# A change to a kernel

A Trainium2 kernel in raw Bass. Each change is traced through the code before it is run; then its result is given, and at the end why.

## The inputs

From the reference program:

~~~python
kernel_name = 'mk_prb_d1_jaxref_r8_58ccf2'
_drawn_inputs = setup_inputs
def setup_inputs(seed: int=0):
    np.random.seed(seed)
    _w = jnp.asarray
    def _L0_attn_setup():
        import jax, jax.numpy as jnp
        import numpy as np
        B, S, D = (2, 256, 256)
        N_HEADS, N_KV_HEADS = (16, 4)
        HEAD_DIM = D // N_HEADS
        def _apply_rope(xh, positions):
            Dh = xh.shape[-1]
            half = Dh // 2
            freqs = 1.0 / 10000.0 ** (jnp.arange(half, dtype=jnp.float32) / half)
            angles = positions[:, None].astype(jnp.float32) * freqs[None, :]
            cos, sin = (jnp.cos(angles), jnp.sin(angles))
            xp = xh.reshape(*xh.shape[:-1], half, 2)
            x0, x1 = (xp[..., 0], xp[..., 1])
            r0 = x0 * cos - x1 * sin
            r1 = x0 * sin + x1 * cos
            return jnp.stack([r0, r1], axis=-1).reshape(xh.shape)
        key = jax.random.key(seed)
        ks = jax.random.split(key, 5)
        x = jax.random.normal(ks[0], (B, S, D), dtype=jnp.float32)
        W_q = jax.random.normal(ks[1], (D, D), dtype=jnp.float32) * 0.02
        W_k = jax.random.normal(ks[2], (D, N_KV_HEADS * HEAD_DIM), dtype=jnp.float32) * 0.02
        W_v = jax.random.normal(ks[3], (D, N_KV_HEADS * HEAD_DIM), dtype=jnp.float32) * 0.02
        W_o = jax.random.normal(ks[4], (D, D), dtype=jnp.float32) * 0.02
        return {'x': x, 'W_q': W_q, 'W_k': W_k, 'W_v': W_v, 'W_o': W_o}
    _L0_attn_in = _L0_attn_setup()
    def _L0_ffn_setup():
        import jax, jax.numpy as jnp
        import numpy as np
        NUM_EXPERTS = 8
        TOP_K = 2
        HIDDEN = 256
        INTER = 256
        SWIGLU_LIMIT = 7.0
        BATCH, SEQ = (4, 256)
        key = jax.random.key(seed)
        k0, k1, k2, k3, k4 = jax.random.split(key, 5)
        x = jax.random.normal(k0, (BATCH, SEQ, HIDDEN), jnp.float32)
        Wr = jax.random.normal(k1, (HIDDEN, NUM_EXPERTS), jnp.float32) * 0.02
        Wg = jax.random.normal(k2, (NUM_EXPERTS, HIDDEN, INTER), jnp.float32) * 0.02
        Wu = jax.random.normal(k3, (NUM_EXPERTS, HIDDEN, INTER), jnp.float32) * 0.02
        Wd = jax.random.normal(k4, (NUM_EXPERTS, INTER, HIDDEN), jnp.float32) * 0.02
        return {'hidden_states': x, 'Wr': Wr, 'Wg': Wg, 'Wu': Wu, 'Wd': Wd}
    _L0_ffn_in = _L0_ffn_setup()
    _d = {'L0_attn_x': _L0_attn_in['x'], 'L0_attn_W_q': _L0_attn_in['W_q'], 'L0_attn_W_k': _L0_attn_in['W_k'], 'L0_attn_W_v': _L0_attn_in['W_v'], 'L0_attn_W_o': _L0_attn_in['W_o'], 'L0_ffn_Wr': _L0_ffn_in['Wr'], 'L0_ffn_Wg': _L0_ffn_in['Wg'], 'L0_ffn_Wu': _L0_ffn_in['Wu'], 'L0_ffn_Wd': _L0_ffn_in['Wd']}
    _x0 = _d['L0_attn_x']
    _d['L0_attn_x'] = jax.random.normal(jax.random.fold_in(jax.random.key(seed), 1), (2, 1024, 256), dtype=_x0.dtype)
    del _x0
    return _d
def setup_inputs(seed=0):
    import zlib
    import numpy as np
    out = dict(_drawn_inputs(seed))
    spreads = {}
    factors = {'L0_attn_W_q': 8.0,
     'L0_attn_W_k': 8.0,
     'L0_attn_W_v': 8.0,
     'L0_attn_W_o': 8.0,
     'L0_ffn_Wr': 5.458,
     'L0_ffn_Wg': 4.736,
     'L0_ffn_Wu': 4.683,
     'L0_ffn_Wd': 4.686}
    for name, (base, spread) in spreads.items():
        noise = np.random.default_rng([zlib.crc32(name.encode()), seed]).standard_normal(out[name].shape)
        drawn = base * np.exp(spread * noise) if base else spread * noise
        out[name] = jnp.asarray(drawn.astype(out[name].dtype))
    for name, factor in factors.items():
        out[name] = (out[name] * factor).astype(out[name].dtype)
    return out
~~~

## The kernel

This version passes the check below. Parts that the changes do not touch are left out, as marked.

~~~python
import math
from contextlib import ExitStack
import numpy as np
import concourse.bass as bass
from concourse import mybir
F32 = mybir.dt.float32
F32R = mybir.dt.float32r
BF16 = mybir.dt.bfloat16
I32 = mybir.dt.int32
U32 = mybir.dt.uint32
ALU = mybir.AluOpType
ACT = mybir.ActivationFunctionType
X_AXIS = mybir.AxisListType.X
P = 128
HD = 16
# ... lines 16 to 18 left out
def build(nc, x, w_q, w_k, w_v, w_o, w_r, w_g, w_u, w_d, cos_t, sin_t, out):
    B, S, D = x.shape
    C = D // P
    NH = w_q.shape[1] // HD
    KV = w_k.shape[1] // HD
    R = NH // KV
    E, _, F = w_g.shape
    NT = B * S // P
    ST_T = S // P
    G = B * KV
    HALF = S // 2
    KT = S // P
    QT = HALF // P
    TB = 4
    STACK = 4 * HD
    QUART = HALF // 2
    KCOLS = HALF + QUART
    SLOTS = 2 * NT + E - 1
    STEPS = R // 2 * QT
# ... lines 38 to 43 stand in the diff
    out_t = out.rearrange("b (t p) d -> p (b t) d", p=P)
    q_hl = nc.dram_tensor("q_hl", [B, NH, 2 * HD, S], F32, kind="Internal").ap()
    k_st = nc.dram_tensor("k_st", [B, KV, STACK, 2, KCOLS], F32, kind="Internal").ap()
    xn_d = nc.dram_tensor("xn_d", [NT * P, D], F32, kind="Internal").ap()
    rows_out = nc.dram_tensor("rows_out", [SLOTS * P, D], F32, kind="Internal").ap()
    with ExitStack() as ctx:
        def sb(name, shape, dt=F32):
            return ctx.enter_context(nc.sbuf_tensor(name, shape, dt))
        def sem(name):
            return ctx.enter_context(nc.semaphore(name))
        big = sb("big", [P, E * C * 3 * F])
        wgu = big[:, 0:E * C * 2 * F].rearrange("p (e c n) -> p e c n", e=E, c=C)
        wdn = big[:, E * C * 2 * F:].rearrange("p (e c n) -> p e c n", e=E, c=C)
        KC = KV // 2
        attn_t = big[:, 0:KC * B * S].rearrange("p (c t) -> p c t", c=KC)
        probs = [big[:, KC * B * S + i * R * HALF:KC * B * S + (i + 1) * R * HALF]
                 .rearrange("p (r q) -> p r q", r=R) for i in range(2)]
        xs = sb("xs", [P, NT, D])
# ... lines 62 to 68 stand in the diff
        rope_a = [sb(f"rope_a{m}", [P, KCOLS]) for m in range(3)]
        rope_b = [sb(f"rope_b{m}", [P, HALF]) for m in range(3)]
        rope_hi = [sb(f"rope_hi{m}", [P, KCOLS], F32R) for m in range(3)]
        rope_low = sb("rope_low", [P, 3, KCOLS], F32R)
        rope_lo = [rope_low[:, m, :] for m in range(3)]
        stats = [sb(f"stats{h}", [P, TB, 6]) for h in range(2)]
        mean_var = [sb(f"mean_var{h}", [P, TB, 2]) for h in range(2)]
        std = [sb(f"std{h}", [P, TB]) for h in range(2)]
        rstd = [sb(f"rstd{h}", [P, TB]) for h in range(2)]
        neg_shift = [sb(f"neg_shift{h}", [P, TB]) for h in range(2)]
# ... lines 79 to 93 stand in the diff
        sums = sb("sums", [P, E, 2 * NT])
        totals = sb("totals", [P, E, 2 * NT])
        limit = sb("limit", [P, E, NT])
        over = sb("over", [P, E, NT])
# ... lines 98 to 104 stand in the diff
        slot_ei = sb("slot_ei", [P, SLOTS], I32)
# ... lines 106 to 116 stand in the diff
        def in_spare(n, width):
            return spare[:, n * width:(n + 1) * width]
        rows = [in_spare(i, D) for i in range(4)]
        rows_t = [in_spare(4 + i, D).rearrange("p (c n) -> p c n", c=C) for i in range(2)]
        act_g = [in_spare(6 + i, F) for i in range(2)]
        act_h = [in_spare(8 + i, F) for i in range(2)]
        act_t = [in_spare(10 + i, F).rearrange("p (c n) -> p c n", c=C) for i in range(2)]
# ... lines 124 to 131 left out
        ones_r = sb("ones_r", [P, P], F32R)
        v_st = [sb(f"v_st{p}", [P, KT, 32]) for p in range(2)]
        mx = [sb(f"mx{h}", [P, R * QT, 2]) for h in range(2)]
        neg_mx = sb("neg_mx", [P, R * QT])
        m_split = sb("m_split", [P, 32], F32R)
        m_turned = [sb(f"m_turned{h}", [P, 32]) for h in range(2)]
        rden = sb("rden", [P, HALF // 32])
# ... lines 139 to 147 stand in the diff
        def half_bank(i):
            return bank[i // 2][:, 512 * (i % 2):512 * (i % 2) + 512]
# ... lines 150 to 162 stand in the diff
        o_ps = half_bank(7)
        wo_ps = mx_ps
        def side(o, s):
            return o.rearrange("p (n d) -> p n d", d=32)[:, :, HD * s:HD * (s + 1)]
        x_loaded = [sem(f"x_loaded{k}") for k in range(4)]
        small_loaded = sem("small_loaded")
        wo_loaded = sem("wo_loaded")
        experts_loaded = sem("experts_loaded")
        xn_stored = sem("xn_stored")
        pool_made = sem("pool_made")
# ... lines 173 to 177 left out
        xn_ready = sem("xn_ready")
# ... lines 179 to 181 left out
        vr_taken = sem("vr_taken")
        pj_ready = sem("pj_ready")
        pj_copied = sem("pj_copied")
# ... lines 185 to 191 left out
        route = sem("route")
        choices_ready = sem("choices_ready")
        counts_ready = sem("counts_ready")
# ... lines 195 to 200 left out
        in_row_ready = sem("in_row_ready")
        inverse_ready = sem("inverse_ready")
        tokens_ready = sem("tokens_ready")
# ... lines 204 to 241 left out
        BLOCKS = 2 * B
        PARTS = [(k, 2) for k in range(BLOCKS - 1)] + [(k, m) for k in range(BLOCKS) for m in range(2)] + [(BLOCKS - 1, 2)]
        NP = len(PARTS)
        VECTOR_COS = (3, 5, 7)
        AHEAD = 2
        def part_rows(q):
            return P if PARTS[q][1] < 2 else KV * HD
        def part_cols(q):
            return HALF if PARTS[q][1] < 2 else KCOLS
        def vector_cos(q):
            return PARTS[q][0] == BLOCKS - 1 or q in VECTOR_COS
        def projected(k, m):
            if k == BLOCKS - 1:
                return pj_ps[k][m]
            return xn_t[k][:, m, :] if m < 2 else rope_hi[k][:, 0:HALF].bitcast(F32)
# ... lines 257 to 276 left out
        def _(sp):
            for k in range(2 * B):
                sp.dma_start(xs[:, k * TB:(k + 1) * TB, :], xt[:, k * TB:(k + 1) * TB, :]).then_inc(x_loaded[k], 16)
            wo_rows = w_o.rearrange("(r c s d) n -> r s d c n", r=R, s=2, d=HD)
            with sp.Fori(0, E) as e:
                for c in range(C):
# ... lines 283 to 285 left out
            for r in range(R):
                for s in range(2):
                    sp.dma_start(wo_s[32 * r + HD * s:32 * r + HD * (s + 1), :, :], wo_rows[r, s]).then_inc(wo_loaded, 16)
            def store_part(q):
# ... lines 290 to 297 left out
                else:
                    for j, half in enumerate((rope_hi, rope_hi, rope_lo, rope_lo)):
                        sp.dma_start(k_st[b, :, HD * j:HD * (j + 1), k % 2, :],
                                     half[n][0:KV * HD, :].bitcast(F32)).then_inc(done, 16)
# ... lines 302 to 310 left out
            def load_q(g, h, i, heads=(0, 1)):
                b, kv = g // KV, g % KV
                src = q_hl[b].rearrange("(r k) d q -> k d r q", k=KV)[kv][:, :, h * HALF:(h + 1) * HALF]
                for s in heads:
                    for j in range(2):
                        rows_from = STACK * s + 2 * HD * j
                        sp.dma_start(qs[i][rows_from:rows_from + 2 * HD, :, :].bitcast(F32),
                                     src[:, s::2, :]).then_inc(q_loaded[i], 16)
            def load_ka(g, p):
                src = k_st[g // KV, g % KV]
                sp.dma_start(ka[p][0:STACK, :, :].bitcast(F32), src[:, :, QUART:KCOLS]).then_inc(ka_loaded[p], 16)
                sp.dma_start(ka[p][STACK:P, :, :].bitcast(F32), src[:, :, 0:HALF]).then_inc(ka_loaded[p], 16)
            def load_kb(g, p):
                src = k_st[g // KV, g % KV]
# ... lines 325 to 367 left out
            for t in range(NT):
                sp.wait_ge(fin_ready, t + 1)
                sp.dma_start(out_t[:, t, :], fin[t % 4]).then_inc(stored[t % 4], 16)
            for i in range(4):
                sp.wait_ge(stored[i], 16 * NT // 4)
        @block.gpsimd
# ... lines 374 to 397 stand in the diff
            pool.memset(starts[:, 0:1], 0.0).then_inc(pool_made, 1)
            pool.iota(partition_no[:, :], pattern=[[0, 1]], base=0, channel_multiplier=1,
                      allow_small_or_imprecise_dtypes=True).then_inc(pool_made, 1)
# ... lines 401 to 407 stand in the diff
            for m in mx:
                pool.memset(m[:, 0:STEPS, 1:2], -FAR).then_inc(stacks_padded, 1)
            pool.sem_inc(o_t_free, 2)
            def gather_rows(t):
                pool.indirect_dma_start(
                    out=rows[t % 4], out_offset=None, in_=xn_d[:, :],
                    in_offset=bass.IndirectOffsetOnAxis(ap=token_of[:, t:t + 1], axis=0)).then_inc(rows_loaded[t % 4], 16)
            def times_cos(q):
                (k, m), n, rows_q = PARTS[q], q % 3, part_rows(q)
                if not vector_cos(q):
                    pool.wait_ge(pj_copied, 3 * k + m + 1)
                    if q >= 3:
                        pool.wait_ge(hi_ready, q - 2)
                        pool.wait_ge(lo_ready, q - 2)
                    pool.tensor_tensor(rope_a[n][0:rows_q, 0:HALF], projected(k, m)[0:rows_q, :],
                                       cos_s[0:rows_q, k % 2 * HALF:(k % 2 + 1) * HALF], ALU.mult).then_inc(cos_done, 1)
            def times_sin(q):
                (k, m), n, rows_q = PARTS[q], q % 3, part_rows(q)
                pool.wait_ge(swapped, q + 1)
                pool.tensor_tensor(rope_b[n][0:rows_q, :], rope_b[n][0:rows_q, :],
# ... lines 428 to 440 stand in the diff
                q = t - 4 + AHEAD
                if q < NP:
                    if q >= 3:
                        times_cos(q)
                    times_sin(q)
            def stage_v(g, p):
                pool.tensor_copy(v_st[p][:, :, 0:HD],
                                 v_all[:, (g // KV) * ST_T:(g // KV + 1) * ST_T, (g % KV) * HD:(g % KV + 1) * HD]).then_inc(v_staged, 1)
            pool.wait_ge(vr_taken, 4 * B)
# ... lines 450 to 454 left out
            def mix_tile(t):
# ... lines 456 to 465 left out
                pool.tensor_tensor(y_got[0][:, :], y_got[0][:, :], y_got[1][:, :], ALU.add).then_inc(mix, 1)
                pool.wait_ge(mix, 4 * t + 3)
                pool.tensor_tensor(xs[:, t, :], xs[:, t, :], y_got[0][:, :], ALU.add).then_inc(mix, 1)
                pool.wait_ge(mix, 4 * t + 4)
            MIX_UNITS = 12
            for u in range(2 * G - 1):
# ... lines 472 to 475 left out
                pool.tensor_tensor(side(o_n[h], g % 2), side(o_q, 0),
                                   rden[:, :].unsqueeze(2).to_broadcast([P, HALF // 32, HD]), ALU.mult).then_inc(divided, 1)
# ... lines 478 to 480 left out
                if g % 2 and g < G - 1:
                    pool.wait_ge(attn_ready, g + h)
                    q0 = g // KV * S + h * HALF
                    pool.tensor_copy(attn_t[:, g % KV // 2, q0:q0 + HALF], o_t[h]).then_inc(o_t_free, 1)
                if h and g < G - 2:
                    pool.wait_ge(products_done, 2 * KT * (g + 1))
                    stage_v(g + 2, g % 2)
        @block.scalar
        def _(act):
# ... lines 490 to 496 stand in the diff
            act.dma_start(sin_s[:, :], sin_t).then_inc(small_loaded, 16)
            def copy_columns(k):
                for c in range(C):
                    act.wait_ge(tr_ready, C * k + c + 1)
                    act.activation(xn_t[k][:, c, :], tr_ps[c], ACT.Copy).then_inc(xn_t_ready, 1)
# ... lines 502 to 508 stand in the diff
                act.wait_ge(shift_ready, k + 1)
                for j in range(TB // 2, TB):
                    last = act.activation(xn[:, k * TB + j, :], xs[:, k * TB + j, :], ACT.Identity,
                                          bias=neg_shift[k % 2][:, j:j + 1], scale=rstd[k % 2][:, j:j + 1])
                last.then_inc(xn_ready, 1)
                if k:
                    copy_columns(k - 1)
# ... lines 516 to 528 stand in the diff
                if q >= 3:
                    act.wait_ge(qk_stored[n], stored_before(q))
                act.activation(rope_hi[n][0:rows_q, 0:part_cols(q)], rope_a[n][0:rows_q, 0:part_cols(q)],
                               ACT.Copy).then_inc(hi_ready, 1)
            def take_gain(v, k):
                act.wait_ge(mx_scored, scored(v, 4 * k))
                act.activation(gain[k % 2], max_bank(v, 4 * k), ACT.Relu).then_inc(gain_ready, 1)
# ... lines 536 to 555 left out
            for q in range(AHEAD - 1):
                high_part(q)
            for t in range(NP):
                expert(t, t % 2, first=t == 0)
                if t + AHEAD - 1 < NP:
                    high_part(t + AHEAD - 1)
# ... lines 562 to 566 left out
            def exps(u, first=False, ahead=True):
                for kt in range(KT):
# ... lines 569 to 571 left out
                    for j in range(2):
                        act.wait_ge(st_ready, 2 * s + j + 1)
                        act.activation(probs[kt % 2][:, 2 * j:2 * j + 2, :].rearrange("p r q -> p (r q)"),
                                       st_ps[j][:, :], ACT.Exp, scale=1.0 / math.sqrt(HD)).then_inc(exp_done, 1)
# ... lines 576 to 581 left out
        def _(dve):
            dve.sem_inc(o_free, 1)
            for b in range(B):
                for h in range(2):
                    k = 2 * b + h
                    t0 = b * ST_T + h * TB
                    N_LN = 2
# ... lines 589 to 601 stand in the diff
                    dve.wait_ge(stats_ready, k + 1)
                    nc.vector.scalar_tensor_tensor(neg_shift[h][:, :], mean_var[h][:, :, 0], -1.0, rstd[h][:, :],
                                                   ALU.mult, ALU.mult).then_inc(shift_ready, 1)
                    for j in range(TB // 2):
                        last = nc.vector.tensor_scalar(xn[:, t0 + j, :], xs[:, t0 + j, :], mean_var[h][:, j, 0:1],
                                                       rstd[h][:, j:j + 1], ALU.subtract, ALU.mult)
                    last.then_inc(xn_ready, 1)
            for b in range(B):
                for h in range(2):
# ... lines 611 to 625 stand in the diff
                link(nc.vector.tensor_reduce(top[:, k, :], lg[:, :, :], X_AXIS, ALU.max))
                link(nc.vector.tensor_tensor(cand[:, :, :], lg[:, :, :],
                                             top[:, k, :].unsqueeze(2).to_broadcast([P, NT, E]), ALU.is_ge))
                link(nc.vector.scalar_tensor_tensor(cand[:, :, :], cand[:, :, :], -float(E), numbers,
                                                    ALU.mult, ALU.add))
                link(nc.vector.tensor_reduce(choice[:, k, :], cand[:, :, :], X_AXIS, ALU.min))
                link(nc.vector.tensor_tensor(onehot[:, k, :, :], cand[:, :, :],
                                             choice[:, k, :].unsqueeze(2).to_broadcast([P, NT, E]), ALU.is_equal))
            pick(logits, 0)
            link(nc.vector.scalar_tensor_tensor(logits2[:, :, :], onehot[:, 0, :, :], -FAR, logits[:, :, :],
                                                ALU.mult, ALU.add))
            pick(logits2, 1)
            nc.vector.engine_nop().then_inc(choices_ready, 1)
            nc.vector.tensor_tensor(gate_t[:, 0, :], top[:, 1, :], top[:, 0, :], ALU.subtract).then_inc(diff_ready, 1)
            flat = "p e n -> p (e n)"
            sums_flat, totals_flat = sums[:, :, :].rearrange(flat), totals[:, :, :].rearrange(flat)
            dve.wait_ge(counts_ready, 1)
            link(nc.vector.tensor_tensor_scan(sums_flat, within[:, :, :].rearrange(flat), total_ps, 0.0, ALU.mult, ALU.add))
            link(nc.vector.tensor_tensor(over[:, :, :], sums[:, :, 2 * NT - 1:].to_broadcast([P, E, NT]),
                                         limit[:, :, :], ALU.is_gt))
# ... lines 646 to 651 stand in the diff
            link(nc.vector.tensor_tensor(totals[:, :, :], totals[:, :, :],
                                         onehot[:, :, :, :].rearrange("p k t e -> p e (k t)"), ALU.mult))
            link(nc.vector.reduce_sum(place[:, :], totals[:, :, :].rearrange("p e n -> p n e"), axis=X_AXIS))
# ... lines 655 to 675 stand in the diff
                    dve.wait_ge(cos_done, q)
                    dve.wait_ge(sin_done, q)
                    added = nc.vector.tensor_tensor(rope_a[n][0:rows_q, 0:HALF], rope_a[n][0:rows_q, 0:HALF],
                                                    rope_b[n][0:rows_q, :], ALU.add)
                    if PARTS[q - 1][1] < 2:
                        added.then_inc(rope_done, 1)
                    else:
# ... lines 683 to 686 left out
            def rope_step(q):
# ... lines 688 to 696 left out
                if q < NP:
                    (k, m), n, rows_q = PARTS[q], q % 3, part_rows(q)
                    if k < BLOCKS - 1:
                        dve.wait_ge(pj_copied, 3 * k + m + 1)
# ... lines 701 to 703 left out
                        dve.wait_ge(rope_done, q - 2)
                    nc.vector.stream_shuffle(rope_b[n][0:rows_q, :], projected(k, m)[0:rows_q, :],
                                             [d ^ 1 for d in range(32)]).then_inc(swapped, 1)
                    if vector_cos(q):
                        dve.wait_ge(hi_ready, q - 2)
                        dve.wait_ge(lo_ready, q - 2)
                        nc.vector.tensor_tensor(rope_a[n][0:rows_q, 0:HALF], projected(k, m)[0:rows_q, :],
# ... lines 711 to 717 stand in the diff
            nc.vector.tensor_scalar(slot_ei[:, :], slot_e[:, :], float(E - 1), None, ALU.min).then_inc(experts_known, 1)
            rope_step(0)
            dve.wait_ge(gate_exp, 1)
            link(nc.vector.tensor_scalar(gate_t[:, 2, :], gate_t[:, 1, :], 1.0, None, ALU.add))
            link(nc.vector.reciprocal(gate[:, 0, :], gate_t[:, 2, :]))
            nc.vector.tensor_tensor(gate[:, 1, :], gate_t[:, 1, :], gate[:, 0, :], ALU.mult).then_inc(gates_ready, 1)
            for q in range(1, AHEAD):
# ... lines 725 to 730 left out
            def take_b(v, h, k):
# ... lines 732 to 736 left out
                nc.vector.tensor_tensor_reduce(larger, max_bank(v, i + 1), gain[k % 2], scale=1.0, scalar=-FAR,
                                               op0=ALU.add, op1=ALU.max,
# ... lines 739 to 778 left out
            for t in range(NP):
# ... lines 780 to 782 left out
                rope_sum(t + AHEAD)
                rope_step(t + AHEAD)
# ... lines 785 to 799 left out
            def invert_sums(u):
                dve.wait_ge(o_free, u + 2)
                nc.vector.reciprocal(rden[:, :], o_q.rearrange("p (n d) -> p n d", d=32)[:, :, HD]).then_inc(rden_ready, 1)
# ... lines 803 to 830 left out
            def finish(n):
                for t in out_tiles(n):
# ... lines 833 to 835 left out
                    nc.vector.tensor_tensor(fin[t % 4], wo_ps[t % 3][:, 0:D], xs[:, t, :], ALU.add).then_inc(fin_ready, 1)
# ... lines 837 to 841 left out
            nc.vector.transpose(attn_t[:, KC - 1, (B - 1) * S:(B - 1) * S + HALF], o_n[0]).then_inc(attn_ready, 1)
# ... lines 843 to 846 left out
            nc.vector.tensor_tensor(side(o_n[1], 1), side(o_q, 0),
                                    rden[:, :].unsqueeze(2).to_broadcast([P, HALF // 32, HD]), ALU.mult).then_inc(divided, 1)
            dve.wait_ge(divided, u + 2)
            nc.vector.transpose(attn_t[:, KC - 1, (B - 1) * S + HALF:B * S], o_n[1]).then_inc(attn_ready, 1)
            finish(2)
        @block.tensor
# ... lines 853 to 858 stand in the diff
                    if k:
                        pe.wait_ge(xn_t_ready, C * (k - 1) + c + 1)
                    for j in range(TB):
                        last = nc.tensor.transpose(tr_ps[c][:, j * P:(j + 1) * P],
# ... lines 863 to 876 stand in the diff
                for m in parts:
                    rows_m = (P, P, KV * HD)[m]
                    if k >= 2:
                        pe.wait_ge(pj_copied, 3 * (k - 2) + m + 1)
                    for c in range(C):
                        last = mm(pj_ps[k][m][0:rows_m, :], wqk[:, c, m * P:m * P + rows_m], xn_t[k][:, c, :],
                                  start=(c == 0), stop=(c == C - 1))
                    last.then_inc(pj_ready, 1)
            pe.wait_ge(vr_taken, 4 * B)
# ... lines 886 to 897 stand in the diff
                    pe.wait_ge(in_row_ready, n // 8 + 1)
# ... lines 899 to 905 stand in the diff
                    pe.wait_ge(mx_taken, taken(v, 3 * k - 1))
                low, high = max_bank(v, i), max_bank(v, i + 1)
                mm(low.rearrange("p (c n) -> p c n", c=2), qs[q][0:STACK, j, rows], ka[p][0:STACK, :, QUART:HALF],
                   start=True, stop=True).then_inc(mx_scored, 1)
                mm(high.rearrange("p (c n) -> p c n", c=2), qs[q][STACK:P, j, rows], ka[p][STACK:P, :, 0:QUART],
                   start=True, stop=True).then_inc(mx_scored, 1)
            def score_high(v, q, p, k, waited=False):
# ... lines 913 to 915 left out
                mm(max_bank(v, i).rearrange("p (c n) -> p c n", c=2), qs[q][STACK:P, j, rows], ka[p][STACK:P, :, QUART:HALF],
                   start=True, stop=True).then_inc(mx_scored, 1)
            def score_low(v, q, p, k):
                i, j, rows = 4 * k + 3, k // QT, slice(k % QT * P, (k % QT + 1) * P)
                pe.wait_ge(gain_ready, STEPS * v + k + 1)
                mm(max_bank(v, i).rearrange("p (c n) -> p c n", c=2), qs[q][0:STACK, j, rows], ka[p][0:STACK, :, 0:QUART],
# ... lines 922 to 941 left out
            def to_columns(t, i):
                for c in range(C):
                    last = nc.tensor.transpose(xt_ps[i % 2][:, c * P:(c + 1) * P], rows[i][:, c * P:(c + 1) * P], ident[:, :])
                last.then_inc(xt_ready, 1)
            def gate_up(t, i):
                e = expert_of(i)
                pe.wait_ge(rows_t_ready, t + 1)
                for c in range(C):
                    last = mm(gu_ps[i % 2][:, :], rows_t[i % 2][:, c, :], wgu[:, e, c, :], start=(c == 0), stop=(c == C - 1))
                last.then_inc(gu_ready, 1)
            def act_columns(t, i, reused=True):
# ... lines 953 to 955 left out
                for c in range(C):
                    last = nc.tensor.transpose(ht_ps[i % 2][:, c * P:(c + 1) * P], act_h[i % 2][:, c * P:(c + 1) * P], ident[:, :])
                last.then_inc(ht_ready, 1)
            def down(t, i, reused, y=None):
# ... lines 960 to 963 left out
                for c in range(C):
                    last = mm(y_ps[i % 2] if y is None else y, act_t[i % 2][:, c, :], wdn[:, e, c, :], start=(c == 0), stop=(c == C - 1))
                last.then_inc(y_ready, 1)
            def expert(t, i, loads, first=False, last=False, beside=()):
# ... lines 968 to 970 left out
                products(beside[0:1])
                gate_up(t, i)
                if not last:
                    load_expert(t + 1, (i + 1) % 4)
                if not first:
                    act_columns(t - 1, i - 1, not isinstance(t, int) or t >= 2)
# ... lines 977 to 982 stand in the diff
            pe.wait_ge(experts_known, 1)
# ... lines 984 to 989 stand in the diff
            pe.wait_ge(stacks_padded, 5)
            for t in range(NP, SLOTS):
                if t == SLOTS - SHARED:
                    pe.wait_ge(ka_loaded[0], 32)
                expert(t, t % 4, 16 * ((t + 1) // 4 + 1), last=t == SLOTS - 1, beside=shared_with(t))
            act_columns(SLOTS - 1, (SLOTS - 1) % 4)
            down(SLOTS - 2, (SLOTS - 2) % 4, True)
            down(SLOTS - 1, (SLOTS - 1) % 4, False, last_y_ps)
            def scores(q, v, p, kt, s, j, banks=None, parts=(0, 1)):
# ... lines 999 to 1004 left out
                if kt % 2 == 0:
                    for i in parts:
                        mm(out[i], ones_r[half[i], :], ms[v][half[i], j, :], start=True, stop=False)
                for i in parts:
                    if i == 1 and banks is not None:
                        pe.wait_ge(mx_taken, banks)
                    last = mm(out[i], kb[p][half[i], kt // QT, keys], qs[q][half[i], j, :], start=False, stop=True, skip_group_check=kt % 2 == 1)
                if parts[-1] == 1:
                    last.then_inc(st_ready, 1)
            def values(p, kt, s, u, columns=slice(0, HALF)):
# ... lines 1015 to 1018 left out
                for r in range(R):
                    last = mm(o_ps[32 * r:32 * (r + 1), columns], v_st[p][:, key_block(kt), :], probs[kt % 2][:, r, columns],
# ... lines 1021 to 1037 left out
            def project_tile(t, chunks):
                for c in chunks:
# ... lines 1040 to 1050 left out
                    last = mm(wo_ps[t % 3][:, 0:D], attn_t[:, c, t * P:(t + 1) * P], wo_s[:, c, :],
# ... lines 1052 to 1101 left out
def rope_tables(seq):
    half = HD // 2
    freqs = (np.float32(1.0) / np.power(np.float32(10000.0), np.arange(half, dtype=np.float32) / np.float32(half))).astype(np.float32)
    angles = np.arange(seq, dtype=np.float32)[:, None] * freqs[None, :]
    dims = np.arange(P) % HD
# ... lines 1107 to 1112 left out
def kernel(**inputs):
# ... lines 1114 to 1117 left out
    seq = arrays["in_L0_attn_x"].shape[1]
    arrays["rope_cos"], arrays["rope_sin"] = rope_tables(seq)
    args = [nc.dram_tensor(n, a.shape, F32, kind="ExternalInput").ap() for n, a in arrays.items()]
    out = nc.dram_tensor("out", arrays["in_L0_attn_x"].shape, F32, kind="ExternalOutput").ap()
# ... lines 1122 to 1124 left out
~~~

## The check

Each version is built for the chip and then run in the instruction-level simulator with its race detector on. The run must end, and the outputs must be finite and agree with the reference within bounds. A version can fail by a data race, a semaphore race, a deadlock, NaN or inf, wrong values, a read of memory that it has not written, or a refusal by the build. The simulator fills memory that was never written with NaN and refuses most reads of bytes that still belong to an earlier tile. The race detector takes semaphore waits and drains, with what follows from them, as order. Queue order serves between TensorE's matmuls and transposes, except in the row-tile case below; on another engine it does not order a compute instruction's write after an earlier compute instruction's read, whatever the distance. It also counts as data races, when nothing orders them, two engines on one PSUM bank and 32-partition quadrant, reads included; two matmuls from different row tiles of one tiling mode into one bank and quadrant; and two Pool instructions in which different Q7 cores both read or both write the same 16 partitions, the cores being counted from each operand's start partition. A wait on an engine's compute instruction covers its earlier compute instructions. Most reads of SBUF or PSUM bytes last written under another tensor's name are refused, padding included.

## Change 1, to the kernel above

~~~diff
--- before.py
+++ after.py
@@ -38,6 +38,7 @@
     NI = 4 * STEPS
     NTAKEN = 3 * STEPS
     NV = KV * HD + E
+    SW = SLOTS + SLOTS % 2
     assert C == 2 and R == 4 and KT == 8 and QT == 4 and E == 8 and HALF == 512 and F == 256
     assert B == 2 and TB * P == HALF
     xt = x.rearrange("b (t p) d -> p (b t) d", p=P)
@@ -62,7 +63,7 @@
         xn = sb("xn", [P, NT, D])
         xn_t = [sb(f"xn_t{k}", [P, C, HALF]) for k in range(2 * B)]
         wqk = sb("wqk", [P, C, (NH + KV) * HD])
-        wvr = sb("wvr", [P, C, KV * HD + E])
+        wvr = sb("wvr", [P, C, P])
         wo_s = sb("wo_s", [P, KV // 2, D])
         cos_s = sb("cos_s", [P, S])
         sin_s = sb("sin_s", [P, S])
@@ -79,15 +80,16 @@
         eps = sb("eps", [P, 1])
         v_all = sb("v_all", [P, NT, KV * HD])
         ident = sb("ident", [P, P])
-        earlier = sb("earlier", [P, P])
-        ones = sb("ones", [P, P])
+        earlier = sb("earlier", [P, P], BF16)
+        ones = sb("ones", [P, E])
+        ones_b = sb("ones_b", [P, P], BF16)
         logits = sb("logits", [P, NT, E])
         logits2 = sb("logits2", [P, NT, E])
         expert_no = sb("expert_no", [P, 2 * NT, E])
         cand = sb("cand", [P, NT, E])
         top = sb("top", [P, 2, NT])
         choice = sb("choice", [P, 2, NT])
-        onehot = sb("onehot", [P, 2, NT, E])
+        onehot = sb("onehot", [P, 2, NT, E], BF16)
         gate = sb("gate", [P, 2, NT])
         gate_t = sb("gate_t", [P, 3, NT])
         within = sb("within", [P, E, 2 * NT])
@@ -98,7 +100,7 @@
         n_tiles = sb("n_tiles", [P, E])
         ends = sb("ends", [P, E])
         starts = sb("starts", [P, E])
-        slot_row = sb("slot_row", [P, SLOTS])
+        slot_row = sb("slot_row", [P, SW], BF16)
         slot_no = sb("slot_no", [P, SLOTS, E])
         slot_ge = sb("slot_ge", [P, SLOTS, E])
         slot_e = sb("slot_e", [P, SLOTS])
@@ -106,11 +108,11 @@
         place = sb("place", [P, 2 * NT])
         place_i = sb("place_i", [P, 2 * NT], U32)
         place_parts = [sb(f"place_part{i}", [P, 2 * NT], U32) for i in range(2)]
-        place_tile = sb("place_tile", [P, 2 * NT])
-        place_row = sb("place_row", [P, 2 * NT])
-        tile_first = sb("tile_first", [P, 2 * NT])
+        place_tile = sb("place_tile", [P, 2 * NT, 2], BF16)
+        place_row = sb("place_row", [P, 2 * NT, 2], BF16)
+        tile_first = sb("tile_first", [P, 2 * NT, 2], BF16)
         partition_no = sb("partition_no", [P, 1])
-        row_no = sb("row_no", [P, P])
+        row_no = sb("row_no", [P, P], BF16)
         token_of = sb("token_of", [P, SLOTS], U32)
         token_part = sb("token_part", [P, SLOTS])
         spare = xn[:, :, :].rearrange("p t d -> p (t d)")
@@ -139,9 +141,9 @@
         gain = [xn_t[0][:, i, :] for i in range(2)]
         larger = xn_t[1][:, 0, :]
         in_row = spare.bitcast(BF16)[:, 0:2 * NT * P].rearrange("p (n w) -> p n w", w=P)
-        in_tile = rope_low[:, :, :].rearrange("p m q -> p (m q)").bitcast(BF16)[:, 0:2 * NT * 2 * SLOTS].rearrange(
-            "p (n s w) -> p n s w", s=2, w=SLOTS)
-        hot_tile = spare.bitcast(BF16)[:, 2 * NT * P:2 * NT * (P + SLOTS)].rearrange("p (n w) -> p n w", w=SLOTS)
+        in_tile = rope_low[:, :, :].rearrange("p m q -> p (m q)").bitcast(BF16)[:, 0:2 * NT * 2 * SW].rearrange(
+            "p (n s w) -> p n s w", s=2, w=SW)
+        hot_tile = spare.bitcast(BF16)[:, 2 * NT * P:2 * NT * (P + SW)].rearrange("p (n w) -> p n w", w=SW)
         y_got = [rope_a[0][:, k * D:(k + 1) * D] for k in range(2)]
         fin = [rope_a[1 + i // 2][:, i % 2 * D:(i % 2 + 1) * D] for i in range(4)]
         bank = [ctx.enter_context(nc.psum_tensor(f"bank{i}", [P, 1024], F32)) for i in range(4)]
@@ -150,13 +152,14 @@
         tr_ps = [half_bank(0), half_bank(1)]
         vr_ps = [half_bank(2 + k) for k in range(4)]
         pj_ps = [[half_bank(i) for i in ((4, 5, 6) if k % 2 else (0, 1, 3))] for k in range(2 * B)]
-        inverse_ps = half_bank(2)[:, 0:2 * SLOTS]
+        inverse_ps = half_bank(2)[:, 0:2 * SW]
         rank_ps = half_bank(7)[:, 0:2 * NT * E]
         total_ps = half_bank(7)[:, 2 * NT * E:4 * NT * E]
         xt_ps = [half_bank(0)[:, i * D:(i + 1) * D] for i in range(2)]
         ht_ps = [half_bank(1)[:, i * F:(i + 1) * F] for i in range(2)]
         gu_ps = [half_bank(2), half_bank(3)]
         y_ps = [half_bank(7)[:, i * D:(i + 1) * D] for i in range(2)]
+        idle_ps = half_bank(7)[:, 0:P]
         last_y_ps = gu_ps[SLOTS % 2][:, 0:D]
         st_ps = [bank[0], bank[1]]
         mx_ps = [half_bank(4), half_bank(5), half_bank(6)]
@@ -374,24 +377,26 @@
         def _(pool):
             pool.memset(ident[:, :], 0.0).then_inc(pool_made, 1)
             pool.memset(earlier[:, :], 0.0).then_inc(pool_made, 1)
-            pool.memset(ones[:, :], 1.0).then_inc(pool_made, 1)
+            pool.memset(ones_b[:, :], 1.0).then_inc(pool_made, 1)
             pool.wait_ge(pool_made, 3)
             pool.affine_select(out=ident[:, :], in_=ident[:, :], compare_op=ALU.not_equal, fill=1.0,
                                base=0, pattern=[[-1, P]], channel_multiplier=1).then_inc(pool_made, 1)
             pool.affine_select(out=earlier[:, :], in_=earlier[:, :], compare_op=ALU.is_gt, fill=-1.0,
                                base=0, pattern=[[1, P]], channel_multiplier=-1).then_inc(pool_made, 1)
+            pool.memset(ones[:, :], 1.0).then_inc(pool_made, 1)
             pool.memset(eps[:, :], LN_EPS).then_inc(pool_made, 1)
+            pool.memset(wvr[:, :, NV:], 0.0).then_inc(pool_made, 1)
             pool.iota(expert_no[:, :, :], pattern=[[0, 2 * NT], [1, E]], base=0, channel_multiplier=0,
                       allow_small_or_imprecise_dtypes=True).then_inc(pool_made, 1)
             pool.iota(limit[:, :, :], pattern=[[0, E], [P, NT]], base=0, channel_multiplier=0,
                       allow_small_or_imprecise_dtypes=True).then_inc(pool_made, 1)
             pool.iota(slot_no[:, :, :], pattern=[[1, SLOTS], [0, E]], base=0, channel_multiplier=0,
                       allow_small_or_imprecise_dtypes=True).then_inc(pool_made, 1)
-            pool.iota(tile_first[:, :], pattern=[[0, 2], [P, NT]], base=0, channel_multiplier=0,
+            pool.iota(tile_first[:, :, :], pattern=[[0, 2], [P, NT], [0, 2]], base=0, channel_multiplier=0,
                       allow_small_or_imprecise_dtypes=True).then_inc(pool_made, 1)
             pool.iota(row_no[:, :], pattern=[[1, P]], base=0, channel_multiplier=0,
                       allow_small_or_imprecise_dtypes=True).then_inc(pool_made, 1)
-            pool.iota(slot_row[:, :], pattern=[[1, SLOTS]], base=0, channel_multiplier=0,
+            pool.iota(slot_row[:, :], pattern=[[1, SW]], base=0, channel_multiplier=0,
                       allow_small_or_imprecise_dtypes=True).then_inc(pool_made, 1)
             pool.memset(within[:, :, 1:], 1.0).then_inc(pool_made, 1)
             pool.memset(within[:, :, 0:1], 0.0).then_inc(pool_made, 1)
@@ -401,7 +406,7 @@
             for p in range(2):
                 pool.memset(v_st[p][:, :, HD + 1:], 0.0).then_inc(pool_made, 1)
                 pool.memset(v_st[p][:, :, HD:HD + 1], 1.0).then_inc(pool_made, 1)
-            pool.wait_ge(pool_made, 20)
+            pool.wait_ge(pool_made, 22)
             for m in ms:
                 pool.memset(m[:, :, :].bitcast(F32), 0.0).then_inc(stacks_padded, 1)
             pool.memset(ones_r[:, :].bitcast(F32), 1.0).then_inc(stacks_padded, 1)
@@ -428,13 +433,14 @@
                                    sin_s[0:rows_q, k % 2 * HALF:(k % 2 + 1) * HALF], ALU.mult).then_inc(sin_done, 1)
             pool.wait_ge(small_loaded, 16 * 6)
             pool.wait_ge(xn_stored, 16 * 2 * B)
+            times_cos(0)
             pool.wait_ge(tokens_ready, 1)
             for t in range(4):
                 gather_rows(t)
-                if t:
-                    times_cos(t - 1)
-                if 0 < t <= AHEAD:
-                    times_sin(t - 1)
+            times_sin(0)
+            times_cos(1)
+            times_sin(1)
+            times_cos(2)
             for t in range(4, SLOTS):
                 pool.wait_ge(xt_ready, t - 3)
                 gather_rows(t)
@@ -490,7 +496,7 @@
             def by_chunk(w):
                 return w.rearrange("(c p) n -> p c n", p=P)
             act.dma_start(wvr[:, :, 0:KV * HD], by_chunk(w_v)).then_inc(small_loaded, 16)
-            act.dma_start(wvr[:, :, KV * HD:], by_chunk(w_r)).then_inc(small_loaded, 16)
+            act.dma_start(wvr[:, :, KV * HD:NV], by_chunk(w_r)).then_inc(small_loaded, 16)
             act.dma_start(wqk[:, :, 0:NH * HD], by_chunk(w_q)).then_inc(small_loaded, 16)
             act.dma_start(wqk[:, :, NH * HD:], by_chunk(w_k)).then_inc(small_loaded, 16)
             act.dma_start(cos_s[:, :], cos_t).then_inc(small_loaded, 16)
@@ -502,7 +508,7 @@
                 act.wait_ge(xn_ready, 2 * (k + 1))
                 act.dma_start(xn_d[k * TB * P:(k + 1) * TB * P, :].rearrange("(t p) d -> p t d", p=P),
                               xn[:, k * TB:(k + 1) * TB, :]).then_inc(xn_stored, 16)
-            act.wait_ge(pool_made, 6)
+            act.wait_ge(pool_made, 7)
             for k in range(2 * B):
                 act.wait_ge(stats_ready, k + 1)
                 act.activation(std[k % 2][:, :], mean_var[k % 2][:, :, 1], ACT.Sqrt, bias=eps[:, 0:1]).then_inc(std_ready, 1)
@@ -516,13 +522,16 @@
             copy_columns(2 * B - 1)
             act.wait_ge(diff_ready, 1)
             act.activation(gate_t[:, 1, :], gate_t[:, 0, :], ACT.Exp).then_inc(gate_exp, 1)
-            for k in range(BLOCKS - 1):
+            def copy_projected(k):
                 act.wait_ge(pj_ready, 3 * (k + 1))
                 for m in range(3):
                     rows_m = (P, P, KV * HD)[m]
                     act.activation(projected(k, m)[0:rows_m, :], pj_ps[k][m][0:rows_m, :], ACT.Copy).then_inc(pj_copied, 1)
+            copy_projected(0)
             act.wait_ge(hot_tile_ready, 1)
             act.activation(in_tile[:, :, 1, :], hot_tile, ACT.Copy, scale=partition_no[:, 0:1]).then_inc(in_tile_ready, 1)
+            for k in range(1, BLOCKS - 1):
+                copy_projected(k)
             def high_part(q):
                 n, rows_q = q % 3, part_rows(q)
                 act.wait_ge(rope_done, q + 1)
@@ -589,13 +598,18 @@
                     dve.wait_ge(x_loaded[k], 16)
                     if k >= 2:
                         dve.wait_ge(xn_ready, 2 * (k - 1))
-                    for j in range(TB):
+                    for j in range(1 if k >= 2 else 0, TB):
                         last = nc.vector.bn_stats(stats[h][:, j, :], xs[:, t0 + j, :])
                     last.then_inc(dve_ln, 1)
                     dve.wait_ge(dve_ln, N_LN * k + 1)
                     for j in range(TB):
                         last = nc.vector.bn_aggr(mean_var[h][:, j, :], stats[h][:, j, :])
                     last.then_inc(stats_ready, 1)
+                    if 1 <= k < 2 * B - 1:
+                        dve.wait_ge(x_loaded[k + 1], 16)
+                        if k >= 2:
+                            dve.wait_ge(xn_ready, 2 * (k - 1))
+                        nc.vector.bn_stats(stats[1 - h][:, 0, :], xs[:, t0 + TB, :])
                     dve.wait_ge(std_ready, k + 1)
                     nc.vector.reciprocal(rstd[h][:, :], std[h][:, :]).then_inc(dve_ln, 1)
                     dve.wait_ge(dve_ln, N_LN * k + 2)
@@ -611,15 +625,15 @@
                     k = 2 * b + h
                     t0 = b * ST_T + h * TB
                     dve.wait_ge(vr_ready, k + 1)
-                    vr = vr_ps[k][:, 0:TB * (KV * HD + E)].rearrange("p (t n) -> p t n", t=TB)
+                    vr = vr_ps[k].rearrange("p (t n) -> p t n", t=TB)
+                    nc.vector.tensor_copy(logits[:, t0:t0 + TB, :], vr[:, :, KV * HD:NV]).then_inc(vr_taken, 1)
                     nc.vector.tensor_copy(v_all[:, t0:t0 + TB, :], vr[:, :, 0:KV * HD]).then_inc(vr_taken, 1)
-                    nc.vector.tensor_copy(logits[:, t0:t0 + TB, :], vr[:, :, KV * HD:]).then_inc(vr_taken, 1)
             n_route = [0]
             def link(ins):
                 ins.then_inc(route, 1)
                 n_route[0] += 1
                 dve.wait_ge(route, n_route[0])
-            dve.wait_ge(pool_made, 16)
+            dve.wait_ge(pool_made, 18)
             dve.wait_ge(vr_taken, 4 * B)
             numbers = expert_no[:, 0:NT, :]
             def pick(lg, k):
@@ -646,6 +660,7 @@
             link(nc.vector.reduce_sum(n_tiles[:, :], over[:, :, :], axis=X_AXIS))
             link(nc.vector.tensor_tensor_scan(ends[:, :], ones[:, 0:E], n_tiles[:, :], 0.0, ALU.mult, ALU.add))
             link(nc.vector.tensor_scalar(starts[:, 1:], ends[:, 0:E - 1], float(P), None, ALU.mult))
+            dve.wait_ge(counts_ready, 2)
             link(nc.vector.tensor_tensor(totals_flat, sums_flat, rank_ps, ALU.add))
             link(nc.vector.tensor_tensor(totals[:, :, :], totals[:, :, :],
                                          starts[:, :].unsqueeze(2).to_broadcast([P, E, 2 * NT]), ALU.add))
@@ -655,21 +670,25 @@
             link(nc.vector.tensor_copy(place_i[:, :], place[:, :]))
             nc.vector.tensor_single_scalar(place_parts[0][:, :], place_i[:, :], 7, op=ALU.logical_shift_right)
             link(nc.vector.tensor_single_scalar(place_parts[1][:, :], place_i[:, :], P - 1, op=ALU.bitwise_and))
-            nc.vector.tensor_copy(place_tile[:, :], place_parts[0][:, :])
-            link(nc.vector.tensor_copy(place_row[:, :], place_parts[1][:, :]))
+            nc.vector.tensor_copy(place_tile[:, :, :], place_parts[0][:, :].unsqueeze(2).to_broadcast([P, 2 * NT, 2]))
+            link(nc.vector.tensor_copy(place_row[:, :, :], place_parts[1][:, :].unsqueeze(2).to_broadcast([P, 2 * NT, 2])))
             dve.wait_ge(xn_stored, 16 * 2 * B)
             dve.wait_ge(tr_ready, C * 2 * B)
-            nc.vector.tensor_tensor(hot_tile, place_tile[:, :].unsqueeze(2).to_broadcast([P, 2 * NT, SLOTS]),
-                                    slot_row[:, :].unsqueeze(1).to_broadcast([P, 2 * NT, SLOTS]),
+            def in_pairs(a):
+                return a.rearrange("p n (a b) -> p n a b", b=2)
+            def of_number(pairs, width):
+                return pairs.unsqueeze(2).to_broadcast([P, pairs.shape[1], width // 2, 2])
+            def of_column(row, count):
+                return row.rearrange("p (a b) -> p a b", b=2).unsqueeze(1).to_broadcast([P, count, row.shape[1] // 2, 2])
+            nc.vector.tensor_tensor(in_pairs(hot_tile), of_number(place_tile[:, :, :], SW), of_column(slot_row[:, :], 2 * NT),
                                     ALU.is_equal).then_inc(hot_tile_ready, 1)
             dve.wait_ge(hot_tile_ready, 1)
-            nc.vector.tensor_tensor(in_tile[:, :, 0, :], hot_tile, tile_first[:, :].unsqueeze(2).to_broadcast([P, 2 * NT, SLOTS]),
+            nc.vector.tensor_tensor(in_pairs(in_tile[:, :, 0, :]), in_pairs(hot_tile), of_number(tile_first[:, :, :], SW),
                                     ALU.mult).then_inc(in_tile_ready, 1)
             for i in range(4):
                 n = slice(8 * i, 8 * (i + 1))
-                nc.vector.tensor_tensor(in_row[:, n, :],
-                                        place_row[:, n].unsqueeze(2).to_broadcast([P, 8, P]),
-                                        row_no[:, :].unsqueeze(1).to_broadcast([P, 8, P]), ALU.is_equal).then_inc(in_row_ready, 1)
+                nc.vector.tensor_tensor(in_pairs(in_row[:, n, :]), of_number(place_row[:, n, :], P), of_column(row_no[:, :], 8),
+                                        ALU.is_equal).then_inc(in_row_ready, 1)
             def rope_sum(q):
                 if 1 <= q <= NP:
                     n, rows_q = (q - 1) % 3, part_rows(q - 1)
@@ -711,7 +730,7 @@
                                                 cos_s[0:rows_q, k % 2 * HALF:(k % 2 + 1) * HALF], ALU.mult).then_inc(cos_done, 1)
             dve.wait_ge(inverse_ready, 1)
             link(nc.vector.tensor_copy(token_part[:, :], inverse_ps[:, 0:SLOTS]))
-            nc.vector.tensor_tensor(token_of[:, :], inverse_ps[:, SLOTS:], token_part[:, :], ALU.add).then_inc(tokens_ready, 1)
+            nc.vector.tensor_tensor(token_of[:, :], inverse_ps[:, SW:SW + SLOTS], token_part[:, :], ALU.add).then_inc(tokens_ready, 1)
             link(nc.vector.tensor_tensor(slot_ge[:, :, :], ends[:, :].unsqueeze(1).to_broadcast([P, SLOTS, E]),
                                          slot_no[:, :, :], ALU.is_le))
             link(nc.vector.reduce_sum(slot_e[:, :], slot_ge[:, :, :], axis=X_AXIS))
@@ -853,6 +872,8 @@
         def _(pe):
             mm = nc.tensor.matmul
             pe.wait_ge(pool_made, 5)
+            for _ in range(24):
+                mm(idle_ps, ident[:, :], ident[:, :], start=True, stop=True)
             def columns(k):
                 pe.wait_ge(xn_ready, 2 * (k + 1))
                 for c in range(C):
@@ -863,14 +884,17 @@
                                                    xn[:, k * TB + j, c * P:(c + 1) * P], ident[:, :])
                     last.then_inc(tr_ready, 1)
             columns(0)
+            for _ in range(10):
+                mm(idle_ps, ident[:, :], ident[:, :], start=True, stop=True)
             pe.wait_ge(small_loaded, 16 * 6)
+            pe.wait_ge(pool_made, 8)
             for k in range(2 * B):
                 if k < 2 * B - 1:
                     columns(k + 1)
                 pe.wait_ge(xn_t_ready, C * (k + 1))
                 for j in range(TB):
                     for c in range(C):
-                        last = mm(vr_ps[k][:, j * NV:(j + 1) * NV], xn_t[k][:, c, j * P:(j + 1) * P], wvr[:, c, :],
+                        last = mm(vr_ps[k][:, j * P:(j + 1) * P], xn_t[k][:, c, j * P:(j + 1) * P], wvr[:, c, :],
                                   start=(c == 0), stop=(c == C - 1))
                 last.then_inc(vr_ready, 1)
             def queries_keys(k, parts=(0, 1, 2)):
@@ -886,12 +910,11 @@
             queries_keys(0, [0, 1])
             pe.wait_ge(choices_ready, 1)
             hot = onehot[:, :, :, :].rearrange("p k t e -> p e (k t)")
-            mm(rank_ps.rearrange("p (e n) -> p e n", e=E), earlier[:, :], hot, start=True, stop=True)
-            mm(total_ps.rearrange("p (e n) -> p e n", e=E), ones[:, :], hot, start=True, stop=True).then_inc(counts_ready, 1)
+            mm(total_ps.rearrange("p (e n) -> p e n", e=E), ones_b[:, :], hot, start=True, stop=True).then_inc(counts_ready, 1)
+            mm(rank_ps.rearrange("p (e n) -> p e n", e=E), earlier[:, :], hot, start=True, stop=True).then_inc(counts_ready, 1)
             queries_keys(0, [2])
-            for k in range(1, 2 * B - 1):
-                queries_keys(k)
-            queries_keys(2 * B - 1, [0])
+            queries_keys(1)
+            queries_keys(2, [0])
             pe.wait_ge(in_tile_ready, 2)
             for n in range(2 * NT):
                 if n % 8 == 0:
@@ -899,7 +922,8 @@
                 last = mm(inverse_ps, in_row[:, n, :], in_tile[:, n, :, :].rearrange("p s w -> p (s w)"),
                           start=(n == 0), stop=(n == 2 * NT - 1))
             last.then_inc(inverse_ready, 1)
-            queries_keys(2 * B - 1, [1, 2])
+            queries_keys(2, [1, 2])
+            queries_keys(2 * B - 1, [0])
             def score_first(v, q, p, k):
                 i, j, rows = 4 * k, k // QT, slice(k % QT * P, (k % QT + 1) * P)
                 if v or k:
@@ -977,6 +1001,8 @@
                 if not last:
                     pe.wait_ge(rows_loaded[(i + 1) % 4], loads)
                     to_columns(t + 1, (i + 1) % 4)
+                if t < 2:
+                    queries_keys(2 * B - 1, [t + 1])
                 products(beside[1:])
                 if not isinstance(t, int) or t >= 2:
                     down(t - 2, (i - 2) % 4, not isinstance(t, int) or t >= 3)
@@ -984,6 +1010,7 @@
             load_expert(0, 0)
             pe.wait_ge(experts_loaded, 16 * 3 * C * E)
             pe.wait_ge(rows_loaded[0], 16)
+            pe.wait_ge(pj_copied, 3 * (2 * B - 1))
             to_columns(0, 0)
             for t in range(NP):
                 expert(t, t % 4, 16 * ((t + 1) // 4 + 1), first=t == 0)
~~~

### Trace

1. The hunks in order.
- `SW = SLOTS + SLOTS % 2`: SLOTS = 2*16+7 = 39, SW = 40.
- `wvr` grows to [P, 2, 128].
- `earlier`, `onehot`, `slot_row`, `place_tile`, `place_row`, `tile_first`, `row_no` become BF16. `ones` shrinks to [P, E] and `ones_b` is new.
- `in_tile`, `hot_tile`, `inverse_ps` take width SW. `idle_ps` is half_bank(7), columns 0:128.
- Pool: new memsets, shifted `pool_made` counts, times_cos/times_sin moved around the gathers.
- ACT: `pool_made` 7, w_r goes to KV*HD:NV, `copy_projected(0)` comes before the in_tile copy.
- DVE: one bn_stats per block is prefetched; vr copies swap; waits are 18 and a new `counts_ready` 2; paired compares; token read at SW.
- PE: idle matmuls, vr stride P, total before rank with two increments, queries_keys spread out, new `pj_copied` 9 wait.

2. `pool_made` recount. ident, earlier, ones_b = 3; two affine_selects = 5; ones 6; eps 7; wvr 8; expert_no 9; limit 10; slot_no 11; tile_first 12; row_no 13; slot_row 14; within 16; starts 17; partition_no 18; v_st 22. The waits match: ACT 7 covers eps, PE 8 covers the wvr padding, DVE 18 covers partition_no, Pool 22 is the end. PE's wait for 5 covers ident before the idle matmuls.

3. wvr bytes. DMAs write columns 0:64 and 64:72, Pool writes 72:128. PE reads 0:128 after `small_loaded` 96 and `pool_made` 8. All columns are written and the writes are disjoint. The output `j*P:(j+1)*P` reaches 512 columns at j = 3, exactly one bank. DVE's view takes 0:64 and 64:72 of each group. Closed.

4. BF16 exactness. Row numbers reach 127, slot numbers 39, and tile starts are 15*128 = 1920, a small integer times a power of two. Each fits an 8-bit significand. `earlier` holds 0 or -1 and `onehot` 0 or 1; both rank operands are now BF16 and the sum is in fp32 PSUM. Values stay exact.

5. Sizes. in_tile needs 32*80 = 2560 bf16 of rope_low's 3*768*2 = 4608. in_row plus hot_tile need 32*168 = 5376 of 8192. inverse_ps has 80 columns; token reads are 0:39 and 40:79. Column 39 of each half is never read. The paired operands have at most three free dims, for example place_tile as [n, a, b] with a step of 0 on a. New SBUF is wvr +448 B and ones_b +256 B, against reductions in ones (480), earlier (256), row_no (256) and onehot (512): the total shrinks.

6. Does the prefetched bn_stats overwrite something in use? At k=1 it writes stats[0][:, 0] from xs tile 4+4 = 8, which is k=2's first tile. The earlier reader is k=0's bn_aggr, and DVE passed `stats_ready` 1 in k=0. At k=2 it writes stats[1][:, 0] from tile 12, with `stats_ready` 2 passed in k=1. k=2's bn_aggr waits `dve_ln` 5, whose increment follows the prefetch on DVE, and a wait covers earlier instructions. `x_loaded[k + 1]` guards the source. dve_ln still gets two increments per block. Closed.

7. Can the new order of projection work hang? PE: parts 0,1 of block 0, the count matmuls, part 2, block 1, then (2,[0]), which waits `pj_copied` 1. ACT gives that in `copy_projected(0)` after pj_ready 3, which needs nothing from in_tile. ACT then does in_tile on `hot_tile_ready`, then blocks 1 and 2. PE waits `in_tile_ready` 2, runs the inverse, then (2,[1,2]), giving pj_ready 9; (3,[0]) waits pj_copied 4, which ACT's block 1 gives. The new wait of 9 before `to_columns(0, 0)` comes from ACT's block 2. No cycle.

8. Pool: times_cos(0) waits pj_copied 3, already given by copy_projected(0) before tokens. After four gathers, times_sin(0) needs swapped 1 from rope_step(0), times_cos(1) needs 6, times_sin(1) needs swapped 2, times_cos(2) needs 9. DVE's rope_sum(1) needs cos 1 and sin 1, both issued before Pool waits for swapped 2. The lines 725 to 730 between are left out; nothing printed forms a cycle.

9. Banks with the moved projections. pj_ps[2] is halves 0, 1, 3, reused by xt_ps, ht_ps and gu_ps[1]; the wait for pj_copied 9 puts ACT's reads first. pj_ps[3] is halves 4, 5, 6; parts 1 and 2 are issued in experts 0 and 1 with pj_copied 5 and 6 already passed. `if t < 2` meets only Python ints in the printed calls. idle_ps lies in half 7, used only by PE until the counts.

10. The count matmuls. PE issues
`mm(total_ps..., ones_b[:, :], hot, ...).then_inc(counts_ready, 1)` and then
`mm(rank_ps..., earlier[:, :], hot, ...).then_inc(counts_ready, 1)`.
DVE does `dve.wait_ge(counts_ready, 1)`, then the tensor_tensor_scan reading `total_ps`; only after several links comes `dve.wait_ge(counts_ready, 2)`. Where do the two regions lie? rank_ps is `half_bank(7)[:, 0:256]` and total_ps is `half_bank(7)[:, 256:512]`. half_bank(7) is bank[3][:, 512:1024], 512 fp32 = 2 KiB: one PSUM bank. Both span 128 partitions, so all four quadrants.

11. Is the rank matmul ordered with the scan by anything? DVE's wait for 1 is met by the total matmul, the first increment. PE has no wait between the two matmuls, so rank is not after the scan. The scan does not wait for rank's increment, so it is not after rank. Disjoint columns do not help: the Trainium skill's PSUM page says a TensorE write and a VectorE access to the same bank and quadrant collide even at disjoint columns. In the old order rank came first and the single increment sat on the later total matmul, so the scan's wait covered both. The change removed that cover. The check counts this pair as a race on any schedule, since it goes by order.

12. Remaining: after `counts_ready` 2, the read of rank_ps is ordered. The DVE reads of inverse_ps follow inverse_ready, and the gathers follow tokens_ready, so the rows written over in_row come after PE read it. Nothing else fails earlier.

13. Weighing: shapes, counts, precision and waits elsewhere hold. The one certain fault is the scan's read of total_ps in half bank 7 against the unordered rank matmul write to the same bank and quadrants. The forecast is a data race, of the PSUM bank kind, first met at the routing scan.

Verdict before the run: it fails with a data race (chance of passing: 4 in 100).

### Result

The version failed with a data race.

~~~text
PsumBankConflict: PSUM bank conflict (core 0): DVE READ(bank3) and the earlier PE WRITE(bank3) both use PSUM bank 7, partitions 0-31, and nothing orders them: the earlier instruction is PE instruction #104 and engine DVE is only synchronized with PE instructions through #103.
Prior Instruction I-4140 :  PE Matmult out=[dt.float32@bank3_set+512:[[1024, 128], [1, 256]]] in=[dt.bfloat16@onehot_set:[[256, 128], [1, 8], [8, 32]], dt.bfloat16@earlier_set:[[128, 128], [1, 128]]] start_tensor_calc=True stop_tensor_calc=True tile_size=(128, 128) tile_position=(0, 0)  update:S[counts_ready]++1
Current Instruction I-2355 : DVE TensorScalarPtr wait:S[counts_ready]>=1 out=[dt.float32@sums_set:[[256, 128], [1, 256]]] in=[dt.float32@within_set:[[256, 128], [1, 256]], 0, dt.float32@bank3_set+768:[[1024, 128], [1, 256]]] op0=AluOpType.mult reverse0=False op1=AluOpType.add reverse1=False apply_transpose=False is_tensor_scalar_addr=False is_scalar_tensor_tensor=True is_tensor_tensor_scan=True negate_second_output=False  update:S[route]++1
~~~

## Trying a fix

Steps 10 and 11 found this fault: PE instruction #104, I-4140, is the rank matmul at `bank3` +512, and I-2355 is the scan reading `total_ps` at +768, ordered only through #103, the total matmul. The two regions need separate banks; half bank 2 is idle then, and the early scan stays.

~~~diff
--- before.py
+++ after.py
@@ -154,5 +154,5 @@
         pj_ps = [[half_bank(i) for i in ((4, 5, 6) if k % 2 else (0, 1, 3))] for k in range(2 * B)]
         inverse_ps = half_bank(2)[:, 0:2 * SW]
-        rank_ps = half_bank(7)[:, 0:2 * NT * E]
+        rank_ps = half_bank(2)[:, 0:2 * NT * E]
         total_ps = half_bank(7)[:, 2 * NT * E:4 * NT * E]
         xt_ps = [half_bank(0)[:, i * D:(i + 1) * D] for i in range(2)]
~~~

The scan then reads half bank 7 while the rank matmul writes half bank 2. Its earlier user `vr_ps[0]` is covered by `vr_taken` 8; its next, `inverse_ps`, starts after `in_tile_ready` 2, which follows DVE's read of `rank_ps` behind `counts_ready` 2. No count or space total changes, and 256 columns fit. The remaining risk is a fault hidden later, in the moved projections or rope calls beside left-out lines; it weighs less than the clear ordering here. Chance of passing: 85 in 100.

The patched version passed the check.

The pass confirms that separating the banks cures the race, with no order added: the early scan keeps its chance to overlap the rank matmul, and nothing of the change is given up. The forecast's worry about a later fault in the moved projections and rope calls did not come true in this run. The patched version was not run on a chip.

## Why change 1 failed

The check and the Trainium skill's PSUM page decide it: a TensorE write and a VectorE access to one bank and quadrant collide even at disjoint columns, so order is needed. Before the change, rank was issued first and the only increment sat on total, so a wait for 1 covered both matmuls.

On a chip the page gives `PSUM_COLLISION` and wrong read data where the two overlap, so a chip is exposed too. Whether this pair overlaps in time there is not run.

The trace in hindsight. The forecast before the first run was right. Steps 10 and 11 decided it, and the message confirms the pair. Step 1 says that one `bn_stats` per block is prefetched; under `if 1 <= k < 2 * B - 1:` only the first tiles of blocks 2 and 3 are, as step 6 has it, and the forecast does not turn on this.

Recounts agree with steps 2, 5 and 7: 18 and 22 for `pool_made`, 9 for `pj_copied`, 2560 of 4608 elements for `in_tile`, 5376 of 8192 for `in_row` with `hot_tile`. Step 8 rested partly on left-out lines. The failing run could not settle its deadlock doubt, but the patched version, which keeps that order, ran to the end and passed.

To carry over. When a change splits one completion increment over two matmuls or swaps them, recheck for each wait which PE writes are still open, and compare PSUM banks and quadrants rather than columns.
